# A change to a kernel

A Trainium2 kernel in raw Bass. Each change is traced through the code before it is run; then its result is given, and at the end why.

## The reference

~~~python
import numpy as np
import jax
import jax.numpy as jnp
def _softmax(x, axis=-1):
    return jax.nn.softmax(x, axis=axis)
def _gelu(x):
    return jax.nn.gelu(x, approximate=True)
def _silu(x):
    return jax.nn.silu(x)
def _sigmoid(x):
    return jax.nn.sigmoid(x)
def _layernorm(x, axis=-1, eps=1e-05):
    m = jnp.mean(x, axis=axis, keepdims=True)
    v = jnp.var(x, axis=axis, keepdims=True)
    return (x - m) / jnp.sqrt(v + eps)
def _scatter_add(tgt, idx, src, axis=0):
    return tgt.at[idx].add(src)
def _segment_sum(src, seg, n):
    return jax.ops.segment_sum(src, seg, n)
kernel_name = 'mk_cond_resid_d1_seqx_r8_a8d91d'
def setup_inputs(seed: int=0):
    np.random.seed(seed)
    _w = jnp.asarray
    def _rec_inputs():
        import jax
        import jax.numpy as jnp
        _rk = jax.random.key(seed)
        x = -0.000125 + 0.9999 * jax.random.normal(jax.random.fold_in(_rk, 1), (128, 32, 512), jnp.float32)
        _lenS = 32 - jax.random.randint(jax.random.fold_in(_rk, 7), (128,), 0, max(1, 32 // 4) + 1, jnp.int32)
        _lenS2 = 32 - jax.random.randint(jax.random.fold_in(_rk, 8), (128,), 0, max(1, 32 // 4) + 1, jnp.int32)
        itok_B_3_7 = jax.random.randint(jax.random.fold_in(_rk, 11), (128,), 3, 8, jnp.int32)
        return (x, itok_B_3_7)
    x, itok_B_3_7 = _rec_inputs()
    def _L0_cond_setup():
        import jax, jax.numpy as jnp
        import numpy as np
        MAX_LORAS, OUT, IN = (8, 512, 512)
        B, S = (4, 256)
        key = jax.random.key(seed)
        k1, k2, k3 = jax.random.split(key, 3)
        x = jax.random.normal(k1, (B, S, IN), dtype=jnp.float32)
        weight = jax.random.normal(k2, (MAX_LORAS, OUT, IN), dtype=jnp.float32) * 0.02
        adapter_ids = jax.random.randint(k3, (B,), 0, MAX_LORAS, dtype=jnp.int32)
        return {'x': x, 'weight': weight, 'adapter_ids': adapter_ids}
    _L0_cond_all = _L0_cond_setup()
    _L0_cond_in = {k: v for k, v in _L0_cond_all.items() if k in ('weight',)}
    del _L0_cond_all
    return {'x': x, 'itok_B_3_7': itok_B_3_7, 'L0_cond_weight': _L0_cond_in['weight']}
def reference(x, itok_B_3_7, L0_cond_weight):
    import jax
    import jax.numpy as jnp
    def _L0_cond_ref(x, weight, adapter_ids):
        import jax, jax.numpy as jnp
        import numpy as np
        MAX_LORAS, OUT, IN = (8, 512, 512)
        B, S = (4, 256)
        w = weight[adapter_ids]
        return jnp.einsum('bsi,boi->bso', x, w)
    x = x + _L0_cond_ref(x, L0_cond_weight, itok_B_3_7)
    return x
_drawn_inputs = setup_inputs
def setup_inputs(seed=0):
    import zlib
    import numpy as np
    out = dict(_drawn_inputs(seed))
    spreads = {}
    factors = {}
    for name, (base, spread) in spreads.items():
        noise = np.random.default_rng([zlib.crc32(name.encode()), seed]).standard_normal(out[name].shape)
        drawn = base * np.exp(spread * noise) if base else spread * noise
        out[name] = jnp.asarray(drawn.astype(out[name].dtype))
    for name, factor in factors.items():
        out[name] = (out[name] * factor).astype(out[name].dtype)
    return out
~~~

## The kernel

This version passes the check below.

~~~python
from contextlib import ExitStack
import numpy as np
import concourse.bass as bass
from concourse import mybir
from concourse.alu_op_type import AluOpType as ALU
B, S, D, ADAPTERS = 128, 32, 512, 8
P = 128
SEQS = P // S
MIN_TILES = B // SEQS
MAX_TILES = (B + ADAPTERS * (SEQS - 1)) // SEQS
SLOTS = SEQS * MAX_TILES
CHUNKS = D // P
X_BUFS = 6
XT_BUFS = 4
W_BUFS = 3
OUT_BANKS = 4
OUT_BUFS = 8
LEAD = XT_BUFS - 1
TAIL_FROM = 30
PAIR = 2
FIRST_SLOTS = 4 * SEQS
FIRST_ADAPTER = ADAPTERS - 1
FIRST_KEY = 2048
WARM = 2 * P
WARM_UPS = (8, 5, 2, 28)
NO_ROW = B * S
NO_SEQ = B
TAIL_SLOTS = SLOTS - SEQS * TAIL_FROM
KEY = ADAPTERS
MAX_KEY = B * KEY + ADAPTERS - 1 + FIRST_KEY
IN_TABLE = "the table is written from slots that the program has counted itself, all below this bound"
def routed_adapter_kernel(nc, x_t, ids, w_t, out):
    f32, f32r, bf16, i32 = (mybir.dt.float32, mybir.dt.float32r, mybir.dt.bfloat16, mybir.dt.int32)
    COPY = mybir.ActivationFunctionType.Copy
    SP_ENGINE, ACT_ENGINE = mybir.EngineType.SP, mybir.EngineType.Activation
    out_rows = out.rearrange("b s d -> (b s) d")
    ctx = ExitStack()
    with ctx:
        def sb(name, shape, dt):
            return ctx.enter_context(nc.sbuf_tensor(name, shape, dt))
        def ps(name, shape, dt):
            return ctx.enter_context(nc.psum_tensor(name, shape, dt))
        def sem(name):
            return ctx.enter_context(nc.semaphore(name))
        w_hi = sb("w_hi", [P, ADAPTERS, CHUNKS, D], f32r)
        w_lo = sb("w_lo", [P, ADAPTERS, CHUNKS, D], f32r)
        w_raw = [sb(f"w_raw{n}", [P, CHUNKS, D], f32) for n in range(W_BUFS)]
        x_raw = [sb(f"x_raw{n}", [P, SEQS, CHUNKS, S], f32) for n in range(X_BUFS)]
        xt_hi = [sb(f"xt_hi{n}", [P, CHUNKS, SEQS, S], f32r) for n in range(XT_BUFS)]
        xt_lo = [sb(f"xt_lo{n}", [P, CHUNKS, SEQS, S], f32r) for n in range(XT_BUFS)]
        out_tile = [sb(f"out_tile{n}", [P, D], f32) for n in range(OUT_BUFS)]
        row_of = sb("row_of", [P, MAX_TILES], i32)
        seq_of = sb("seq_of", [1, SLOTS], i32)
        spare = sb("spare", [1, TAIL_SLOTS], f32)
        seq_to = sb("seq_to", [1, TAIL_SLOTS], i32)
        rank_of_tile = sb("rank_of_tile", [1, MAX_TILES], i32)
        tile_count = sb("tile_count", [1, 1], i32)
        tail_count = sb("tail_count", [1, 1], i32)
        identity = sb("identity", [P, CHUNKS, P], f32)
        earlier = sb("earlier", [P, P], bf16)
        ones = sb("ones", [P, WARM], bf16)
        eights = sb("eights", [P, P], bf16)
        adapter_no = sb("adapter_no", [P, ADAPTERS], f32)
        key_base = sb("key_base", [1, ADAPTERS], bf16)
        place_no = sb("place_no", [P, SLOTS], f32)
        seq_off = sb("seq_off", [P, P], bf16)
        row_in_seq = sb("row_in_seq", [P, 1], i32)
        row_base = sb("row_base", [P, 1], f32)
        ids_i = sb("ids_i", [P, 1], i32)
        is_own = sb("is_own", [P, ADAPTERS], bf16)
        tiles_i = sb("tiles_i", [P, ADAPTERS], i32)
        sorted_key = sb("sorted_key", [1, ADAPTERS], i32)
        masked = sb("masked", [P, ADAPTERS], f32)
        own_key = sb("own_key", [P, 1], f32)
        own_rank = sb("own_rank", [P, 1], f32)
        own_rank_b = sb("own_rank_b", [P, 1], bf16)
        first_tile = sb("first_tile", [P, 1], f32)
        place = sb("place", [P, 1], f32)
        in_slot = sb("in_slot", [P, SLOTS], bf16)
        tiles_f = sb("tiles_f", [1, 1], f32)
        warm = sb("warm", [1, 1], f32)
        out_ps = [ps(f"out_ps{n}", [P, D], f32) for n in range(OUT_BANKS)]
        count_ps = ps("count_ps", [P, 3, ADAPTERS], f32)
        slot_ps = ps("slot_ps", [P, SLOTS], f32)
        table_ps = ps("table_ps", [1, FIRST_SLOTS + MAX_TILES], f32)
        warm_ps = ps("warm_ps", [P, WARM], f32)
        first_ps, rank_ps = table_ps[:, 0:FIRST_SLOTS], table_ps[:, FIRST_SLOTS:FIRST_SLOTS + MAX_TILES]
        keys, counts, earlier_own = count_ps[:, 0, :], count_ps[:, 1, :], count_ps[:, 2, :]
        ids_loaded = sem("ids_loaded")
        constants_ready = sem("constants_ready")
        identity_clean = sem("identity_clean")
        own_ready = sem("own_ready")
        counts_ready = sem("counts_ready")
        ranks_ready = sem("ranks_ready")
        slots_ready = sem("slots_ready")
        slots_summed = sem("slots_summed")
        seqs_ready = sem("seqs_ready")
        rows_ready = sem("rows_ready")
        tables_ready = sem("tables_ready")
        route_step = sem("route_step")
        x_loaded = [sem(f"x_loaded{n}") for n in range(X_BUFS)]
        w0_loaded = [sem(f"w0_loaded{c}") for c in range(CHUNKS)]
        w_loaded = [sem(f"w_loaded{n}") for n in range(W_BUFS)]
        x0_half_ready = sem("x0_half_ready")
        x_hi_ready = sem("x_hi_ready")
        x_lo_ready = sem("x_lo_ready")
        w_plus_one = sem("w_plus_one")
        w_hi_ready = sem("w_hi_ready")
        w_lo_ready = sem("w_lo_ready")
        product_ready = sem("product_ready")
        out_copied = sem("out_copied")
        stored = [sem(f"stored{n}") for n in range(OUT_BUFS)]
        tail_stored = sem("tail_stored")
        all_stored = sem("all_stored")
        CONSTANTS = {"ones": 1, "eights": 2, "adapter_no": 3, "key_base": 5, "earlier": 6, "place_no": 7, "seq_off": 8,
                     "row_in_seq": 9, "identity": 10}
        def load_rank_0(eng, chunks):
            for c in chunks:
                eng.dma_start(w_raw[0][:, c, :], w_t[FIRST_ADAPTER, :, c, :]).then_inc(w0_loaded[c], 16)
        def wait_w_loaded(eng, rank, c):
            if rank == 0:
                eng.wait_ge(w0_loaded[c], 16)
            else:
                loads_into_buffer = rank // W_BUFS + (rank % W_BUFS != 0)
                eng.wait_ge(w_loaded[rank % W_BUFS], 16 * loads_into_buffer)
        def weight_steps(t):
            if t == 0:
                return [(1, c) for c in range(CHUNKS)]
            rank, c = (t - 1) // CHUNKS + 2, (t - 1) % CHUNKS
            return [(rank, c)] if rank < ADAPTERS else []
        def values_of(engine, table, columns, highest):
            _, values = nc.values_load_multi_w_load_instructions(
                table[0:1, columns], engines=[engine], min_val=0, max_val=highest,
                skip_runtime_bounds_check_because=IN_TABLE)
            return values
        def load_x(eng, n, m, b):
            eng.dma_start(x_raw[n][:, m, :, :], x_t[bass.ds(b, 1), :, :, :].rearrange("b p c r -> (b p) c r")
                          ).then_inc(x_loaded[n], 16)
        def store(eng, n, m, b):
            eng.dma_start(out[bass.ds(b, 1), :, :].rearrange("b s d -> (b s) d"),
                          out_tile[n][S * m:S * m + S, :]).then_inc(tail_stored, 16)
        def conditional(eng, t, tiles):
            return eng.If(tiles > t)
        block = ctx.enter_context(nc.Block())
        @block.sync
        def _(sp):
            sp.dma_start(ids_i[:, :], ids.rearrange("(b o) -> b o", o=1)).then_inc(ids_loaded, 16)
            load_rank_0(sp, (0, 1))
            def load_tile(t, values):
                n = t % X_BUFS
                if t >= X_BUFS:
                    sp.wait_ge(x_lo_ready, t - X_BUFS + 1)
                for m, b in enumerate(values):
                    load_x(sp, n, m, b)
            def load_pair(t):
                values = values_of(SP_ENGINE, seq_of, slice(SEQS * t, SEQS * (t + PAIR)), NO_SEQ)
                for i in range(PAIR):
                    load_tile(t + i, values[SEQS * i:SEQS * i + SEQS])
            sp.wait_ge(seqs_ready, 1)
            first = values_of(SP_ENGINE, seq_of, slice(0, 2 * SEQS), NO_SEQ)
            load_tile(0, first[0:2])
            load_tile(1, first[SEQS:2 * SEQS])
            load_pair(2)
            sp.wait_ge(seqs_ready, 2)
            for t in range(FIRST_SLOTS // SEQS, MIN_TILES, PAIR):
                load_pair(t)
            sp.wait_ge(tables_ready, 2)
            tiles = sp.value_load(tile_count[0:1, 0:1], min_val=MIN_TILES, max_val=MAX_TILES)
            for t in range(MIN_TILES, MAX_TILES):
                with conditional(sp, t, tiles):
                    load_tile(t, values_of(SP_ENGINE, seq_of, slice(SEQS * t, SEQS * t + SEQS), NO_SEQ))
            def store_tile(t):
                at = SEQS * (t - TAIL_FROM)
                values = values_of(SP_ENGINE, seq_to, slice(at, at + 2), B + TAIL_SLOTS - 1)
                sp.wait_ge(out_copied, t + 1)
                for m, b in enumerate(values):
                    store(sp, t % OUT_BUFS, m, b)
            for t in range(TAIL_FROM, MIN_TILES):
                store_tile(t)
            for t in range(MIN_TILES, MAX_TILES):
                with conditional(sp, t, tiles):
                    store_tile(t)
            tail_tiles = sp.value_load(tail_count[0:1, 0:1], min_val=MIN_TILES - TAIL_FROM, max_val=MAX_TILES - TAIL_FROM)
            sp.wait_ge(tail_stored, tail_tiles * (16 * SEQS))
            sp.sem_inc(all_stored, 1)
        @block.gpsimd
        def _(pool):
            def iota(out_, pattern, base, per_partition):
                nc.gpsimd.iota(out_, pattern, base=base, channel_multiplier=per_partition,
                               allow_small_or_imprecise_dtypes=True).then_inc(constants_ready, 1)
            nc.gpsimd.memset(ones[:, :], 1.0).then_inc(constants_ready, 1)
            nc.gpsimd.memset(eights[:, :], float(KEY)).then_inc(constants_ready, 1)
            iota(adapter_no[:, :], [[1, ADAPTERS]], 0, 0)
            iota(key_base[:, :], [[1, ADAPTERS]], 0, 0)
            pool.wait_ge(constants_ready, CONSTANTS["key_base"] - 1)
            nc.gpsimd.memset(key_base[:, FIRST_ADAPTER:FIRST_ADAPTER + 1], float(FIRST_KEY)).then_inc(constants_ready, 1)
            nc.gpsimd.affine_select(out=earlier[:, :], in_=ones[:, 0:P], compare_op=ALU.is_ge, fill=0.0,
                                    base=-1, pattern=[[1, P]], channel_multiplier=-1).then_inc(constants_ready, 1)
            iota(place_no[:, :], [[1, SLOTS]], 0, 0)
            iota(seq_off[:, :], [[0, P]], -B, 1)
            nc.gpsimd.iota(row_in_seq[:, :], [[0, 1]], base=0, channel_multiplier=1).then_inc(constants_ready, 1)
            nc.gpsimd.memset(identity[:, :, :], 0.0).then_inc(identity_clean, 1)
            pool.wait_ge(identity_clean, 1)
            nc.gpsimd.affine_select(out=identity[:, :, :], in_=identity[:, :, :], compare_op=ALU.not_equal, fill=1.0,
                                    base=0, pattern=[[0, CHUNKS], [-1, P]], channel_multiplier=1).then_inc(constants_ready, 1)
            pool.wait_ge(rows_ready, 1)
            for t in range(TAIL_FROM):
                n = t % OUT_BUFS
                pool.wait_ge(out_copied, t + 1)
                nc.gpsimd.indirect_dma_start(
                    out=out_rows, out_offset=bass.IndirectOffsetOnAxis(ap=row_of[:, t:t + 1], axis=0),
                    in_=out_tile[n][:, :], in_offset=None,
                    bounds_check=NO_ROW - 1, oob_is_err=False).then_inc(stored[n], 16)
            for n in range(OUT_BUFS):
                pool.wait_ge(stored[n], 16 * ((TAIL_FROM - 1 - n) // OUT_BUFS + 1))
        @block.scalar
        def _(act):
            load_rank_0(act, (2, 3))
            act.wait_ge(constants_ready, CONSTANTS["ones"])
            nc.scalar.activation(warm[:, :], ones[0:1, 0:1], COPY)
            act.wait_ge(seqs_ready, 1)
            for m, b in enumerate(values_of(ACT_ENGINE, seq_of, slice(2, SEQS), NO_SEQ)):
                load_x(act, 0, m + 2, b)
            def load_rank(j):
                n = j % W_BUFS
                k = act.value_load(sorted_key[0:1, j:j + 1], min_val=0, max_val=MAX_KEY)
                if j >= W_BUFS:
                    act.wait_ge(w_lo_ready, (j - W_BUFS) * CHUNKS + CHUNKS)
                act.dma_start(w_raw[n][:, :, :], w_t[bass.ds(k & (KEY - 1), 1), :, :, :].rearrange("a p c o -> (a p) c o"),
                              cond=k >= KEY if j >= W_BUFS else None, max_dma_last_dim=4 * D).then_inc(w_loaded[n], 16)
            def x_hi_part(t, chunks):
                return nc.scalar.activation(xt_hi[t % XT_BUFS][:, chunks, :, :],
                                            x_raw[t % X_BUFS][:, :, chunks, :].rearrange("p m c r -> p c m r"), COPY)
            def split_x(t):
                act.wait_ge(x_loaded[t % X_BUFS], 16 * SEQS * (t // X_BUFS + 1))
                if t >= XT_BUFS:
                    act.wait_ge(product_ready, t - XT_BUFS + 1)
                if t == 0:
                    x_hi_part(t, slice(0, CHUNKS // 2)).then_inc(x0_half_ready, 1)
                    x_hi_part(t, slice(CHUNKS // 2, CHUNKS)).then_inc(x_hi_ready, 1)
                else:
                    x_hi_part(t, slice(0, CHUNKS)).then_inc(x_hi_ready, 1)
            def split_weight(j, c):
                act.wait_ge(w_plus_one, j + CHUNKS if j else c + 1)
                nc.scalar.activation(w_hi[:, j, c, :], w_raw[j % W_BUFS][:, c, :], COPY).then_inc(w_hi_ready, 1)
            def copy_out(t):
                n = t % OUT_BUFS
                act.wait_ge(product_ready, t + 1)
                if t >= OUT_BUFS:
                    act.wait_ge(stored[n], 16 * (t // OUT_BUFS))
                nc.scalar.activation(out_tile[n][:, :], out_ps[t % OUT_BANKS][:, :], COPY).then_inc(out_copied, 1)
            def copy_out_and_store(t):
                at = SEQS * (t - TAIL_FROM)
                values = values_of(ACT_ENGINE, seq_to, slice(at + 2, at + SEQS), B + TAIL_SLOTS - 1)
                copy_out(t)
                act.wait_ge(out_copied, t + 1)
                for m, b in enumerate(values):
                    store(act, t % OUT_BUFS, m + 2, b)
            split_weight(0, 0)
            split_weight(0, 1)
            split_weight(0, 2)
            split_x(0)
            split_weight(0, 3)
            act.wait_ge(ranks_ready, 1)
            load_rank(1)
            split_x(1)
            split_x(2)
            load_rank(2)
            for t in range(MIN_TILES - LEAD):
                split_x(t + LEAD)
                for j, c in weight_steps(t):
                    split_weight(j, c)
                copy_out(t)
                if t % CHUNKS == 1 and t // CHUNKS + W_BUFS < ADAPTERS:
                    load_rank(t // CHUNKS + W_BUFS)
            act.wait_ge(tables_ready, 2)
            tiles = act.value_load(tile_count[0:1, 0:1], min_val=MIN_TILES, max_val=MAX_TILES)
            for t in range(MIN_TILES - LEAD, MAX_TILES):
                if t + LEAD < MAX_TILES:
                    with conditional(act, t + LEAD, tiles):
                        split_x(t + LEAD)
                if t < TAIL_FROM:
                    copy_out(t)
                elif t < MIN_TILES:
                    copy_out_and_store(t)
                else:
                    with conditional(act, t, tiles):
                        copy_out_and_store(t)
        @block.vector
        def _(dve):
            steps = [0]
            def link(ins):
                steps[0] += 1
                ins.then_inc(route_step, 1)
                dve.wait_ge(route_step, steps[0])
            first, rest = slice(0, FIRST_SLOTS), slice(FIRST_SLOTS, SLOTS)
            dve.wait_ge(constants_ready, CONSTANTS["row_in_seq"])
            link(nc.vector.tensor_scalar(row_in_seq[:, :], row_in_seq[:, :], S - 1, None, ALU.bitwise_and))
            link(nc.vector.tensor_scalar(row_base[:, :], row_in_seq[:, :], float(NO_ROW), None, ALU.add))
            link(nc.vector.tensor_scalar(place_no[:, :], place_no[:, :], 1.0 / SEQS, None, ALU.mult))
            dve.wait_ge(ids_loaded, 16)
            nc.vector.tensor_scalar(is_own[:, :], adapter_no[:, :], ids_i[:, 0:1], None, ALU.is_equal).then_inc(own_ready, 1)
            dve.wait_ge(counts_ready, 1)
            nc.vector.tensor_tensor_reduce(out=masked[:, :], in0=keys, in1=is_own[:, :], scale=1.0,
                                           scalar=0.0, op0=ALU.mult, op1=ALU.add, accum_out=own_key[:, 0:1]
                                           ).then_inc(route_step, 1)
            nc.vector.tensor_scalar(tiles_i[:, :], counts, 1.0 / SEQS, 0.375, ALU.mult, ALU.add).then_inc(route_step, 1)
            steps[0] += 2
            dve.wait_ge(route_step, steps[0])
            link(nc.vector.scalar_tensor_tensor(out=masked[:, :], in0=keys, scalar=own_key[:, 0:1], in1=tiles_i[:, :],
                                                op0=ALU.is_gt, op1=ALU.mult, accum_out=first_tile[:, 0:1]))
            link(nc.vector.tensor_tensor_reduce(out=masked[:, :], in0=earlier_own, in1=is_own[:, :], scale=1.0 / SEQS,
                                                scalar=first_tile[:, 0:1], op0=ALU.mult, op1=ALU.add,
                                                accum_out=place[:, 0:1]))
            for columns in (first, rest):
                nc.vector.tensor_scalar(in_slot[:, columns], place_no[:, columns], place[:, 0:1], None,
                                        ALU.is_equal).then_inc(slots_ready, 1)
            dve.wait_ge(slots_summed, 1)
            nc.vector.tensor_scalar(seq_of[0:1, first], first_ps, float(NO_SEQ), None,
                                    ALU.add).then_inc(seqs_ready, 1)
            link(nc.vector.tensor_scalar(masked[:, :], keys, own_key[:, 0:1], None, ALU.is_gt))
            link(nc.vector.tensor_reduce(out=own_rank[:, :], in_=masked[:, :], axis=mybir.AxisListType.X, op=ALU.add))
            nc.vector.tensor_copy(own_rank_b[:, :], own_rank[:, :]).then_inc(slots_ready, 1)
            def add_one(j, chunks):
                diagonal = w_raw[j % W_BUFS][:, :, :].rearrange("p c (k o) -> p (c k) o", o=P)[
                    :, chunks.start * (CHUNKS + 1):(chunks.stop - 1) * (CHUNKS + 1) + 1:CHUNKS + 1, :]
                for c in range(chunks.start, chunks.stop):
                    wait_w_loaded(dve, j, c)
                nc.vector.tensor_tensor(diagonal, diagonal, identity[:, chunks, :], ALU.add).then_inc(w_plus_one, 1)
            def split_weight(j, c):
                dve.wait_ge(w_hi_ready, j * CHUNKS + c + 1)
                nc.vector.tensor_tensor(w_lo[:, j, c, :], w_raw[j % W_BUFS][:, c, :], w_hi[:, j, c, :].bitcast(f32),
                                        ALU.subtract).then_inc(w_lo_ready, 1)
            def split_x(t):
                dve.wait_ge(x_hi_ready, t + 1)
                nc.vector.tensor_tensor(xt_lo[t % XT_BUFS][:, :, :, :],
                                        x_raw[t % X_BUFS][:, :, :, :].rearrange("p m c r -> p c m r"),
                                        xt_hi[t % XT_BUFS][:, :, :, :].bitcast(f32), ALU.subtract).then_inc(x_lo_ready, 1)
            dve.wait_ge(constants_ready, CONSTANTS["identity"])
            for c in range(CHUNKS):
                add_one(0, slice(c, c + 1))
            dve.wait_ge(slots_summed, 3)
            nc.vector.tensor_copy(rank_of_tile[0:1, :], rank_ps).then_inc(tables_ready, 1)
            split_weight(0, 0)
            nc.vector.max(sorted_key[0:1, :], count_ps[0:1, 0, :]).then_inc(ranks_ready, 1)
            split_weight(0, 1)
            split_weight(0, 2)
            split_x(0)
            split_weight(0, 3)
            nc.vector.tensor_scalar(seq_of[0:1, rest], slot_ps[0:1, rest], float(NO_SEQ), None, ALU.add).then_inc(seqs_ready, 1)
            by_place = slot_ps[:, :].rearrange("p (t m) -> p m t", m=SEQS)
            for m in range(SEQS):
                rows = slice(S * m, S * m + S)
                last = nc.vector.tensor_scalar(row_of[rows, :], by_place[rows, m, :], float(S),
                                               row_base[rows, 0:1], ALU.mult, ALU.add)
            last.then_inc(rows_ready, 1)
            split_x(1)
            tail = slice(SLOTS - TAIL_SLOTS, SLOTS)
            link(nc.vector.scalar_tensor_tensor(out=spare[0:1, :], in0=slot_ps[0:1, tail], scalar=0.0,
                                                in1=place_no[0:1, 0:TAIL_SLOTS], op0=ALU.is_ge, op1=ALU.mult))
            link(nc.vector.tensor_scalar(spare[0:1, :], spare[0:1, :], float(SEQS), float(B), ALU.mult, ALU.add))
            link(nc.vector.tensor_tensor(seq_to[0:1, :], slot_ps[0:1, tail], spare[0:1, :], ALU.add))
            link(nc.vector.tensor_reduce(out=tiles_f[0:1, :], in_=tiles_i[0:1, :], axis=mybir.AxisListType.X, op=ALU.add))
            link(nc.vector.tensor_scalar(tail_count[0:1, :], tiles_f[0:1, :], -float(TAIL_FROM), None, ALU.add))
            nc.vector.tensor_copy(tile_count[0:1, :], tiles_f[0:1, :]).then_inc(tables_ready, 1)
            split_x(2)
            for t in range(MIN_TILES - LEAD):
                split_x(t + LEAD)
                for j, c in weight_steps(t):
                    if c == 0:
                        add_one(j, slice(0, CHUNKS))
                    split_weight(j, c)
            dve.wait_ge(tables_ready, 2)
            tiles = dve.value_load(tile_count[0:1, 0:1], min_val=MIN_TILES, max_val=MAX_TILES)
            for t in range(MIN_TILES, MAX_TILES):
                with conditional(dve, t, tiles):
                    split_x(t)
        @block.tensor
        def _(pe):
            def keep_warm(count):
                for _ in range(count):
                    nc.tensor.matmul(warm_ps[:, :], ones[:, 0:P], ones[:, :], start=True, stop=True)
            pe.wait_ge(constants_ready, CONSTANTS["ones"])
            keep_warm(WARM_UPS[0])
            pe.wait_ge(constants_ready, CONSTANTS["earlier"])
            nc.tensor.matmul(keys, ones[0:1, 0:P], key_base[:, :], start=True, stop=False)
            pe.wait_ge(own_ready, 1)
            nc.tensor.matmul(keys, eights[:, :], is_own[:, :], start=False, stop=True)
            nc.tensor.matmul(counts, ones[:, 0:P], is_own[:, :], start=True, stop=True)
            nc.tensor.matmul(earlier_own, earlier[:, :], is_own[:, :], start=True, stop=True).then_inc(counts_ready, 1)
            keep_warm(WARM_UPS[1])
            pe.wait_ge(constants_ready, CONSTANTS["seq_off"])
            pe.wait_ge(slots_ready, 1)
            nc.tensor.matmul(first_ps, seq_off[:, 0:1], in_slot[:, 0:FIRST_SLOTS], start=True, stop=True
                             ).then_inc(slots_summed, 1)
            pe.wait_ge(slots_ready, 2)
            nc.tensor.matmul(slot_ps[:, :], seq_off[:, :], in_slot[:, :], start=True, stop=True).then_inc(slots_summed, 1)
            keep_warm(WARM_UPS[2])
            pe.wait_ge(slots_ready, 3)
            nc.tensor.matmul(rank_ps, own_rank_b[:, :], in_slot[:, :].rearrange("b (t m) -> b m t", m=SEQS)[:, 0, :],
                             start=True, stop=True).then_inc(slots_summed, 1)
            keep_warm(WARM_UPS[3])
            def multiply(t, rank):
                n, k = t % OUT_BANKS, t % XT_BUFS
                def product(c, left, right, start, stop):
                    return nc.tensor.matmul(out_ps[n][:, :], left[k][:, c, :, :].rearrange("p m r -> p (m r)"),
                                            right[:, bass.ds(rank, 1), c, :].rearrange("p a o -> p (a o)"),
                                            start=start, stop=stop)
                if t >= OUT_BANKS:
                    pe.wait_ge(out_copied, t - OUT_BANKS + 1)
                if t:
                    pe.wait_ge(w_lo_ready, rank * CHUNKS + CHUNKS)
                    pe.wait_ge(x_hi_ready, t + 1)
                for c in range(CHUNKS):
                    if t == 0:
                        pe.wait_ge(w_lo_ready, rank * CHUNKS + (c + 1))
                        if c == 0:
                            pe.wait_ge(x0_half_ready, 1)
                        elif c == CHUNKS // 2:
                            pe.wait_ge(x_hi_ready, 1)
                    product(c, xt_hi, w_hi, c == 0, False)
                    product(c, xt_hi, w_lo, False, False)
                pe.wait_ge(x_lo_ready, t + 1)
                for c in range(CHUNKS):
                    last = product(c, xt_lo, w_hi, False, c == CHUNKS - 1)
                last.then_inc(product_ready, 1)
            def rank_of(t):
                return pe.value_load(rank_of_tile[0:1, t:t + 1], min_val=0, max_val=ADAPTERS - 1)
            pe.wait_ge(tables_ready, 1)
            for t in range(MIN_TILES):
                multiply(t, rank_of(t))
            pe.wait_ge(tables_ready, 2)
            tiles = pe.value_load(tile_count[0:1, 0:1], min_val=MIN_TILES, max_val=MAX_TILES)
            for t in range(MIN_TILES, MAX_TILES):
                with conditional(pe, t, tiles):
                    multiply(t, rank_of(t))
def kernel(**inputs):
    import concourse.bacc as bacc
    from concourse.bass_utils import run_bass_kernel_spmd
    x = np.asarray(inputs["x"])
    weight = np.asarray(inputs["L0_cond_weight"])
    x_t = np.zeros((B + 1, P, CHUNKS, S), x.dtype)
    x_t[:B] = x.reshape(B, S, CHUNKS, P).transpose(0, 3, 2, 1)
    w_t = np.ascontiguousarray(weight.reshape(ADAPTERS, D, CHUNKS, P).transpose(0, 3, 2, 1))
    arrays = {"in_x": x_t, "in_ids": np.ascontiguousarray(inputs["itok_B_3_7"]), "in_weight": w_t}
    nc = bacc.Bacc("TRN2", target_bir_lowering=False, num_devices=1)
    args = [nc.dram_tensor(name, a.shape, mybir.dt.from_np(a.dtype), kind="ExternalInput").ap()
            for name, a in arrays.items()]
    out = nc.dram_tensor("out", (B + TAIL_SLOTS, S, D), mybir.dt.float32, kind="ExternalOutput").ap()
    routed_adapter_kernel(nc, *args, out)
    result = run_bass_kernel_spmd(nc, [arrays], core_ids=[0])
    return np.asarray(result.results[0]["out"])[:B]
~~~

## The check

Each version is built for the chip and then run in the instruction-level simulator with its race detector on. The run must end, and the outputs must be finite and agree with the reference within bounds. A version can fail by a data race, a semaphore race, a deadlock, NaN or inf, wrong values, a read of memory that it has not written, or a refusal by the build. The simulator fills memory that was never written with NaN and refuses most reads of bytes that still belong to an earlier tile.

## Change 1, to the kernel above

~~~diff
--- before.py
+++ after.py
@@ -15,14 +15,15 @@
 W_BUFS = 3
 OUT_BANKS = 4
 OUT_BUFS = 8
-LEAD = XT_BUFS - 1
+LEAD = XT_BUFS
 TAIL_FROM = 30
 PAIR = 2
-FIRST_SLOTS = 4 * SEQS
+NEXT_SLOTS = 6 * SEQS
 FIRST_ADAPTER = ADAPTERS - 1
 FIRST_KEY = 2048
+FAR = 1000.0
 WARM = 2 * P
-WARM_UPS = (8, 5, 2, 28)
+WARM_UPS = (8, 6, 2, 18)
 NO_ROW = B * S
 NO_SEQ = B
 TAIL_SLOTS = SLOTS - SEQS * TAIL_FROM
@@ -60,14 +61,19 @@
         earlier = sb("earlier", [P, P], bf16)
         ones = sb("ones", [P, WARM], bf16)
         eights = sb("eights", [P, P], bf16)
-        adapter_no = sb("adapter_no", [P, ADAPTERS], f32)
+        adapter_no = sb("adapter_no", [P, ADAPTERS + SEQS], f32)
         key_base = sb("key_base", [1, ADAPTERS], bf16)
+        count_base = sb("count_base", [1, ADAPTERS], bf16)
+        least_tiles = sb("least_tiles", [P, ADAPTERS], f32)
+        slot_no = sb("slot_no", [P, SEQS], f32)
+        off_first = sb("off_first", [P, 1], f32)
+        in_first = sb("in_first", [P, SEQS], bf16)
         place_no = sb("place_no", [P, SLOTS], f32)
         seq_off = sb("seq_off", [P, P], bf16)
         row_in_seq = sb("row_in_seq", [P, 1], i32)
         row_base = sb("row_base", [P, 1], f32)
         ids_i = sb("ids_i", [P, 1], i32)
-        is_own = sb("is_own", [P, ADAPTERS], bf16)
+        is_own = sb("is_own", [P, ADAPTERS + SEQS], bf16)
         tiles_i = sb("tiles_i", [P, ADAPTERS], i32)
         sorted_key = sb("sorted_key", [1, ADAPTERS], i32)
         masked = sb("masked", [P, ADAPTERS], f32)
@@ -80,16 +86,21 @@
         tiles_f = sb("tiles_f", [1, 1], f32)
         warm = sb("warm", [1, 1], f32)
         out_ps = [ps(f"out_ps{n}", [P, D], f32) for n in range(OUT_BANKS)]
-        count_ps = ps("count_ps", [P, 3, ADAPTERS], f32)
+        earlier_ps = ps("earlier_ps", [P, ADAPTERS + SEQS], f32)
         slot_ps = ps("slot_ps", [P, SLOTS], f32)
-        table_ps = ps("table_ps", [1, FIRST_SLOTS + MAX_TILES], f32)
+        table_ps = ps("table_ps", [1, SEQS + MAX_TILES], f32)
         warm_ps = ps("warm_ps", [P, WARM], f32)
-        first_ps, rank_ps = table_ps[:, 0:FIRST_SLOTS], table_ps[:, FIRST_SLOTS:FIRST_SLOTS + MAX_TILES]
-        keys, counts, earlier_own = count_ps[:, 0, :], count_ps[:, 1, :], count_ps[:, 2, :]
+        first_ps, rank_ps = table_ps[:, 0:SEQS], table_ps[:, SEQS:SEQS + MAX_TILES]
+        count_ps = out_ps[OUT_BANKS - 1]
+        keys, counts = count_ps[:, 0:ADAPTERS], count_ps[:, ADAPTERS:2 * ADAPTERS]
+        earlier_own, earlier_first = earlier_ps[:, 0:ADAPTERS], earlier_ps[:, ADAPTERS:ADAPTERS + SEQS]
         ids_loaded = sem("ids_loaded")
         constants_ready = sem("constants_ready")
         identity_clean = sem("identity_clean")
         own_ready = sem("own_ready")
+        earlier_ready = sem("earlier_ready")
+        first_ready = sem("first_ready")
+        first_summed = sem("first_summed")
         counts_ready = sem("counts_ready")
         ranks_ready = sem("ranks_ready")
         slots_ready = sem("slots_ready")
@@ -112,8 +123,8 @@
         stored = [sem(f"stored{n}") for n in range(OUT_BUFS)]
         tail_stored = sem("tail_stored")
         all_stored = sem("all_stored")
-        CONSTANTS = {"ones": 1, "eights": 2, "adapter_no": 3, "key_base": 5, "earlier": 6, "place_no": 7, "seq_off": 8,
-                     "row_in_seq": 9, "identity": 10}
+        CONSTANTS = {"ones": 1, "adapter_no": 4, "earlier": 5, "seq_off": 6, "slot_no": 7, "eights": 8, "key_base": 10,
+                     "count_base": 11, "place_no": 12, "least_tiles": 14, "row_in_seq": 15, "identity": 16}
         def load_rank_0(eng, chunks):
             for c in chunks:
                 eng.dma_start(w_raw[0][:, c, :], w_t[FIRST_ADAPTER, :, c, :]).then_inc(w0_loaded[c], 16)
@@ -145,7 +156,8 @@
         @block.sync
         def _(sp):
             sp.dma_start(ids_i[:, :], ids.rearrange("(b o) -> b o", o=1)).then_inc(ids_loaded, 16)
-            load_rank_0(sp, (0, 1))
+            sp.wait_ge(constants_ready, CONSTANTS["slot_no"])
+            load_rank_0(sp, (0, 2))
             def load_tile(t, values):
                 n = t % X_BUFS
                 if t >= X_BUFS:
@@ -157,12 +169,13 @@
                 for i in range(PAIR):
                     load_tile(t + i, values[SEQS * i:SEQS * i + SEQS])
             sp.wait_ge(seqs_ready, 1)
-            first = values_of(SP_ENGINE, seq_of, slice(0, 2 * SEQS), NO_SEQ)
-            load_tile(0, first[0:2])
-            load_tile(1, first[SEQS:2 * SEQS])
+            load_tile(0, values_of(SP_ENGINE, seq_of, slice(0, 2), NO_SEQ))
+            sp.wait_ge(seqs_ready, 2)
+            load_tile(1, values_of(SP_ENGINE, seq_of, slice(SEQS, 2 * SEQS), NO_SEQ))
             load_pair(2)
-            sp.wait_ge(seqs_ready, 2)
-            for t in range(FIRST_SLOTS // SEQS, MIN_TILES, PAIR):
+            load_pair(4)
+            sp.wait_ge(seqs_ready, 3)
+            for t in range(NEXT_SLOTS // SEQS, MIN_TILES, PAIR):
                 load_pair(t)
             sp.wait_ge(tables_ready, 2)
             tiles = sp.value_load(tile_count[0:1, 0:1], min_val=MIN_TILES, max_val=MAX_TILES)
@@ -189,15 +202,22 @@
                 nc.gpsimd.iota(out_, pattern, base=base, channel_multiplier=per_partition,
                                allow_small_or_imprecise_dtypes=True).then_inc(constants_ready, 1)
             nc.gpsimd.memset(ones[:, :], 1.0).then_inc(constants_ready, 1)
+            iota(adapter_no[:, :], [[1, ADAPTERS + SEQS]], 0, 0)
+            pool.wait_ge(constants_ready, 2)
+            nc.gpsimd.memset(adapter_no[:, ADAPTERS:ADAPTERS + SEQS], float(FIRST_ADAPTER)).then_inc(constants_ready, 2)
+            nc.gpsimd.affine_select(out=earlier[:, :], in_=ones[:, 0:P], compare_op=ALU.is_ge, fill=0.0,
+                                    base=-1, pattern=[[1, P]], channel_multiplier=-1).then_inc(constants_ready, 1)
+            iota(seq_off[:, :], [[0, P]], -B, 1)
+            iota(slot_no[:, :], [[1, SEQS]], 0, 0)
             nc.gpsimd.memset(eights[:, :], float(KEY)).then_inc(constants_ready, 1)
-            iota(adapter_no[:, :], [[1, ADAPTERS]], 0, 0)
             iota(key_base[:, :], [[1, ADAPTERS]], 0, 0)
             pool.wait_ge(constants_ready, CONSTANTS["key_base"] - 1)
             nc.gpsimd.memset(key_base[:, FIRST_ADAPTER:FIRST_ADAPTER + 1], float(FIRST_KEY)).then_inc(constants_ready, 1)
-            nc.gpsimd.affine_select(out=earlier[:, :], in_=ones[:, 0:P], compare_op=ALU.is_ge, fill=0.0,
-                                    base=-1, pattern=[[1, P]], channel_multiplier=-1).then_inc(constants_ready, 1)
+            nc.gpsimd.memset(count_base[:, :], 1.5).then_inc(constants_ready, 1)
             iota(place_no[:, :], [[1, SLOTS]], 0, 0)
-            iota(seq_off[:, :], [[0, P]], -B, 1)
+            nc.gpsimd.memset(least_tiles[:, :], 0.0).then_inc(constants_ready, 1)
+            pool.wait_ge(constants_ready, CONSTANTS["least_tiles"] - 1)
+            nc.gpsimd.memset(least_tiles[:, FIRST_ADAPTER:FIRST_ADAPTER + 1], 1.0).then_inc(constants_ready, 1)
             nc.gpsimd.iota(row_in_seq[:, :], [[0, 1]], base=0, channel_multiplier=1).then_inc(constants_ready, 1)
             nc.gpsimd.memset(identity[:, :, :], 0.0).then_inc(identity_clean, 1)
             pool.wait_ge(identity_clean, 1)
@@ -215,9 +235,9 @@
                 pool.wait_ge(stored[n], 16 * ((TAIL_FROM - 1 - n) // OUT_BUFS + 1))
         @block.scalar
         def _(act):
-            load_rank_0(act, (2, 3))
             act.wait_ge(constants_ready, CONSTANTS["ones"])
             nc.scalar.activation(warm[:, :], ones[0:1, 0:1], COPY)
+            load_rank_0(act, (1, 3))
             act.wait_ge(seqs_ready, 1)
             for m, b in enumerate(values_of(ACT_ENGINE, seq_of, slice(2, SEQS), NO_SEQ)):
                 load_x(act, 0, m + 2, b)
@@ -266,19 +286,17 @@
             split_x(1)
             split_x(2)
             load_rank(2)
+            split_x(3)
             for t in range(MIN_TILES - LEAD):
+                copy_out(t)
                 split_x(t + LEAD)
                 for j, c in weight_steps(t):
                     split_weight(j, c)
-                copy_out(t)
                 if t % CHUNKS == 1 and t // CHUNKS + W_BUFS < ADAPTERS:
                     load_rank(t // CHUNKS + W_BUFS)
             act.wait_ge(tables_ready, 2)
             tiles = act.value_load(tile_count[0:1, 0:1], min_val=MIN_TILES, max_val=MAX_TILES)
             for t in range(MIN_TILES - LEAD, MAX_TILES):
-                if t + LEAD < MAX_TILES:
-                    with conditional(act, t + LEAD, tiles):
-                        split_x(t + LEAD)
                 if t < TAIL_FROM:
                     copy_out(t)
                 elif t < MIN_TILES:
@@ -286,6 +304,9 @@
                 else:
                     with conditional(act, t, tiles):
                         copy_out_and_store(t)
+                if t + LEAD < MAX_TILES:
+                    with conditional(act, t + LEAD, tiles):
+                        split_x(t + LEAD)
         @block.vector
         def _(dve):
             steps = [0]
@@ -293,32 +314,39 @@
                 steps[0] += 1
                 ins.then_inc(route_step, 1)
                 dve.wait_ge(route_step, steps[0])
-            first, rest = slice(0, FIRST_SLOTS), slice(FIRST_SLOTS, SLOTS)
-            dve.wait_ge(constants_ready, CONSTANTS["row_in_seq"])
-            link(nc.vector.tensor_scalar(row_in_seq[:, :], row_in_seq[:, :], S - 1, None, ALU.bitwise_and))
-            link(nc.vector.tensor_scalar(row_base[:, :], row_in_seq[:, :], float(NO_ROW), None, ALU.add))
-            link(nc.vector.tensor_scalar(place_no[:, :], place_no[:, :], 1.0 / SEQS, None, ALU.mult))
+            first, rest = slice(SEQS, NEXT_SLOTS), slice(NEXT_SLOTS, SLOTS)
+            dve.wait_ge(constants_ready, CONSTANTS["slot_no"])
             dve.wait_ge(ids_loaded, 16)
             nc.vector.tensor_scalar(is_own[:, :], adapter_no[:, :], ids_i[:, 0:1], None, ALU.is_equal).then_inc(own_ready, 1)
+            link(nc.vector.tensor_scalar(off_first[:, :], ids_i[:, 0:1], float(FIRST_ADAPTER), FAR, ALU.not_equal, ALU.mult))
+            dve.wait_ge(earlier_ready, 1)
+            nc.vector.scalar_tensor_tensor(out=in_first[:, :], in0=earlier_first, scalar=off_first[:, 0:1], in1=slot_no[:, :],
+                                           op0=ALU.add, op1=ALU.is_equal).then_inc(first_ready, 1)
             dve.wait_ge(counts_ready, 1)
-            nc.vector.tensor_tensor_reduce(out=masked[:, :], in0=keys, in1=is_own[:, :], scale=1.0,
+            nc.vector.tensor_tensor_reduce(out=masked[:, :], in0=keys, in1=is_own[:, 0:ADAPTERS], scale=1.0,
                                            scalar=0.0, op0=ALU.mult, op1=ALU.add, accum_out=own_key[:, 0:1]
                                            ).then_inc(route_step, 1)
-            nc.vector.tensor_scalar(tiles_i[:, :], counts, 1.0 / SEQS, 0.375, ALU.mult, ALU.add).then_inc(route_step, 1)
+            dve.wait_ge(constants_ready, CONSTANTS["least_tiles"])
+            dve.wait_ge(first_summed, 1)
+            nc.vector.tensor_scalar(seq_of[0:1, 0:SEQS], first_ps, float(NO_SEQ), None, ALU.add).then_inc(seqs_ready, 1)
+            nc.vector.scalar_tensor_tensor(out=tiles_i[:, :], in0=counts, scalar=1.0 / SEQS, in1=least_tiles[:, :],
+                                           op0=ALU.mult, op1=ALU.max).then_inc(route_step, 1)
             steps[0] += 2
             dve.wait_ge(route_step, steps[0])
-            link(nc.vector.scalar_tensor_tensor(out=masked[:, :], in0=keys, scalar=own_key[:, 0:1], in1=tiles_i[:, :],
-                                                op0=ALU.is_gt, op1=ALU.mult, accum_out=first_tile[:, 0:1]))
-            link(nc.vector.tensor_tensor_reduce(out=masked[:, :], in0=earlier_own, in1=is_own[:, :], scale=1.0 / SEQS,
-                                                scalar=first_tile[:, 0:1], op0=ALU.mult, op1=ALU.add,
+            nc.vector.scalar_tensor_tensor(out=masked[:, :], in0=keys, scalar=own_key[:, 0:1], in1=tiles_i[:, :],
+                                           op0=ALU.is_gt, op1=ALU.mult, accum_out=first_tile[:, 0:1]
+                                           ).then_inc(route_step, 1)
+            nc.vector.tensor_scalar(place_no[:, :], place_no[:, :], 1.0 / SEQS, None, ALU.mult).then_inc(route_step, 1)
+            steps[0] += 2
+            dve.wait_ge(route_step, steps[0])
+            link(nc.vector.tensor_tensor_reduce(out=masked[:, :], in0=earlier_own, in1=is_own[:, 0:ADAPTERS],
+                                                scale=1.0 / SEQS, scalar=first_tile[:, 0:1], op0=ALU.mult, op1=ALU.add,
                                                 accum_out=place[:, 0:1]))
-            for columns in (first, rest):
-                nc.vector.tensor_scalar(in_slot[:, columns], place_no[:, columns], place[:, 0:1], None,
-                                        ALU.is_equal).then_inc(slots_ready, 1)
+            nc.vector.tensor_scalar(in_slot[:, :], place_no[:, :], place[:, 0:1], None, ALU.is_equal).then_inc(slots_ready, 1)
+            link(nc.vector.tensor_scalar(masked[:, :], keys, own_key[:, 0:1], None, ALU.is_gt))
             dve.wait_ge(slots_summed, 1)
-            nc.vector.tensor_scalar(seq_of[0:1, first], first_ps, float(NO_SEQ), None,
+            nc.vector.tensor_scalar(seq_of[0:1, first], slot_ps[0:1, first], float(NO_SEQ), None,
                                     ALU.add).then_inc(seqs_ready, 1)
-            link(nc.vector.tensor_scalar(masked[:, :], keys, own_key[:, 0:1], None, ALU.is_gt))
             link(nc.vector.tensor_reduce(out=own_rank[:, :], in_=masked[:, :], axis=mybir.AxisListType.X, op=ALU.add))
             nc.vector.tensor_copy(own_rank_b[:, :], own_rank[:, :]).then_inc(slots_ready, 1)
             def add_one(j, chunks):
@@ -336,18 +364,20 @@
                 nc.vector.tensor_tensor(xt_lo[t % XT_BUFS][:, :, :, :],
                                         x_raw[t % X_BUFS][:, :, :, :].rearrange("p m c r -> p c m r"),
                                         xt_hi[t % XT_BUFS][:, :, :, :].bitcast(f32), ALU.subtract).then_inc(x_lo_ready, 1)
+            nc.vector.max(sorted_key[0:1, :], keys[0:1, :]).then_inc(ranks_ready, 1)
             dve.wait_ge(constants_ready, CONSTANTS["identity"])
             for c in range(CHUNKS):
                 add_one(0, slice(c, c + 1))
-            dve.wait_ge(slots_summed, 3)
+            split_weight(0, 0)
+            dve.wait_ge(slots_summed, 2)
             nc.vector.tensor_copy(rank_of_tile[0:1, :], rank_ps).then_inc(tables_ready, 1)
-            split_weight(0, 0)
-            nc.vector.max(sorted_key[0:1, :], count_ps[0:1, 0, :]).then_inc(ranks_ready, 1)
             split_weight(0, 1)
             split_weight(0, 2)
             split_x(0)
             split_weight(0, 3)
             nc.vector.tensor_scalar(seq_of[0:1, rest], slot_ps[0:1, rest], float(NO_SEQ), None, ALU.add).then_inc(seqs_ready, 1)
+            link(nc.vector.tensor_scalar(row_in_seq[:, :], row_in_seq[:, :], S - 1, None, ALU.bitwise_and))
+            link(nc.vector.tensor_scalar(row_base[:, :], row_in_seq[:, :], float(NO_ROW), None, ALU.add))
             by_place = slot_ps[:, :].rearrange("p (t m) -> p m t", m=SEQS)
             for m in range(SEQS):
                 rows = slice(S * m, S * m + S)
@@ -364,6 +394,7 @@
             link(nc.vector.tensor_scalar(tail_count[0:1, :], tiles_f[0:1, :], -float(TAIL_FROM), None, ALU.add))
             nc.vector.tensor_copy(tile_count[0:1, :], tiles_f[0:1, :]).then_inc(tables_ready, 1)
             split_x(2)
+            split_x(3)
             for t in range(MIN_TILES - LEAD):
                 split_x(t + LEAD)
                 for j, c in weight_steps(t):
@@ -383,20 +414,21 @@
             pe.wait_ge(constants_ready, CONSTANTS["ones"])
             keep_warm(WARM_UPS[0])
             pe.wait_ge(constants_ready, CONSTANTS["earlier"])
+            pe.wait_ge(own_ready, 1)
+            nc.tensor.matmul(earlier_ps[:, :], earlier[:, :], is_own[:, :], start=True, stop=True).then_inc(earlier_ready, 1)
+            pe.wait_ge(constants_ready, CONSTANTS["count_base"])
+            own = is_own[:, 0:ADAPTERS]
             nc.tensor.matmul(keys, ones[0:1, 0:P], key_base[:, :], start=True, stop=False)
-            pe.wait_ge(own_ready, 1)
-            nc.tensor.matmul(keys, eights[:, :], is_own[:, :], start=False, stop=True)
-            nc.tensor.matmul(counts, ones[:, 0:P], is_own[:, :], start=True, stop=True)
-            nc.tensor.matmul(earlier_own, earlier[:, :], is_own[:, :], start=True, stop=True).then_inc(counts_ready, 1)
+            nc.tensor.matmul(keys, eights[:, :], own, start=False, stop=True)
+            nc.tensor.matmul(counts, ones[0:1, 0:P], count_base[:, :], start=True, stop=False)
+            nc.tensor.matmul(counts, ones[:, 0:P], own, start=False, stop=True).then_inc(counts_ready, 1)
+            pe.wait_ge(first_ready, 1)
+            nc.tensor.matmul(first_ps, seq_off[:, 0:1], in_first[:, :], start=True, stop=True).then_inc(first_summed, 1)
             keep_warm(WARM_UPS[1])
-            pe.wait_ge(constants_ready, CONSTANTS["seq_off"])
             pe.wait_ge(slots_ready, 1)
-            nc.tensor.matmul(first_ps, seq_off[:, 0:1], in_slot[:, 0:FIRST_SLOTS], start=True, stop=True
-                             ).then_inc(slots_summed, 1)
-            pe.wait_ge(slots_ready, 2)
             nc.tensor.matmul(slot_ps[:, :], seq_off[:, :], in_slot[:, :], start=True, stop=True).then_inc(slots_summed, 1)
             keep_warm(WARM_UPS[2])
-            pe.wait_ge(slots_ready, 3)
+            pe.wait_ge(slots_ready, 2)
             nc.tensor.matmul(rank_ps, own_rank_b[:, :], in_slot[:, :].rearrange("b (t m) -> b m t", m=SEQS)[:, 0, :],
                              start=True, stop=True).then_inc(slots_summed, 1)
             keep_warm(WARM_UPS[3])
@@ -408,12 +440,14 @@
                                             start=start, stop=stop)
                 if t >= OUT_BANKS:
                     pe.wait_ge(out_copied, t - OUT_BANKS + 1)
+                elif t == OUT_BANKS - 1:
+                    pe.wait_ge(ranks_ready, 1)
                 if t:
                     pe.wait_ge(w_lo_ready, rank * CHUNKS + CHUNKS)
                     pe.wait_ge(x_hi_ready, t + 1)
                 for c in range(CHUNKS):
                     if t == 0:
-                        pe.wait_ge(w_lo_ready, rank * CHUNKS + (c + 1))
+                        pe.wait_ge(w_lo_ready, c + 1)
                         if c == 0:
                             pe.wait_ge(x0_half_ready, 1)
                         elif c == CHUNKS // 2:
@@ -426,8 +460,9 @@
                 last.then_inc(product_ready, 1)
             def rank_of(t):
                 return pe.value_load(rank_of_tile[0:1, t:t + 1], min_val=0, max_val=ADAPTERS - 1)
+            multiply(0, 0)
             pe.wait_ge(tables_ready, 1)
-            for t in range(MIN_TILES):
+            for t in range(1, MIN_TILES):
                 multiply(t, rank_of(t))
             pe.wait_ge(tables_ready, 2)
             tiles = pe.value_load(tile_count[0:1, 0:1], min_val=MIN_TILES, max_val=MAX_TILES)
~~~

### Trace

1. Diff in order.
   - Constants: LEAD 3→4, NEXT_SLOTS = 24, FAR, WARM_UPS.
   - SBUF: adapter_no and is_own grow to 12 columns. New: count_base, least_tiles, slot_no, off_first, in_first.
   - PSUM: count_ps becomes out_ps[3]; earlier_ps is new; table_ps is [1, 4+38].
   - Semaphores: earlier_ready, first_ready, first_summed are new; CONSTANTS is renumbered.
   - SP: wait before the rank-0 loads, chunks (0,2); tile 0 on seqs_ready 1, tiles 1–5 on 2, the rest on 3.
   - Pool: constants reordered, one increment by 2.
   - ACT: chunks (1,3); split_x(3) in the prologue; copy_out before split_x(t+4).
   - DVE: early route for tile 0; max moved earlier; row_in_seq arithmetic moved later; split_x(3) added.
   - PE: earlier matmul first, counts seeded with 1.5, multiply(0,0) static, ranks_ready wait at t=3.

2. Space. PSUM holds 4 out banks + earlier, slot, table, warm = 8 banks. SBUF large buffers: 64+64+24+12+16+16+2 = 198 KiB plus about 4 KiB of small ones, against about 208 usable. Growth is under 200 bytes of payload. This fits.

3. Does the Pool count match CONSTANTS? ones 1; iota adapter_no 2; memset `then_inc(constants_ready, 2)` 4; earlier 5; seq_off 6; slot_no 7; eights 8; key_base iota 9, memset 10; count_base 11; place_no 12; least_tiles 13 then 14; row_in_seq 15; identity 16. All match. The internal waits are 2, 9 and 13, each the value of the iota or memset being overwritten. `earlier` reads ones after the wait for 2, so ones is complete.

4. Is an increment by 2 on a compute instruction legal? The Trainium skill's overview says compute semaphores increment by 1. It describes no refusal by the builder, and then_inc takes a value. If the increment were taken as 1, the identity wait of 16 would stop at 15 and hang. The printed code treats the amount as an ordinary argument, so this stays a residual risk rather than a demonstrated fault.

5. Are constants written before first use?
   - DVE waits 7 before is_own and in_first (slot_no 7, adapter_no 4).
   - PE waits 5 for earlier, then 11, which covers seq_off 6, eights 8, key_base 10 and count_base 11.
   - DVE waits 14 before least_tiles and place_no.
   - The old row_in_seq wait is gone; `dve.wait_ge(constants_ready, CONSTANTS["identity"])` (16) comes before the moved arithmetic, and row_in_seq is 15.

6. Values for tile 0. is_own[:,8:12] is ids==7. earlier_first[b,m] is the count of earlier sequences of adapter 7. off_first is 0 for adapter 7 and 1000 otherwise. in_first therefore places the first four sequences of adapter 7 in slots 0..3. first_ps sums b−128; adding 128 gives the sequence, or 128 where none matches, which is the zero row of x_t. The general route agrees: adapter 7 has key 2048+8c, so first_tile = 0 and place = earlier/4, and its rank is 0. multiply(0, 0) uses the weight loaded from FIRST_ADAPTER.

7. Tile counts. (c + 1.5)/4 equals the old c/4 + 0.375, exact in fp32. The maximum with least_tiles forces one tile for adapter 7 when it is empty; worst 37 + 1 = 38 = MAX_TILES. An empty tile 0 has row_of ≥ 4096, which the indirect store skips.

8. Written bits in bank 3. keys starts, keys accumulates and finishes, then counts starts and clears bits for the bank without clearing data, then counts accumulates on its own columns, whose bits were just set. The PSUM page says that only bits are cleared, so finished keys survive. rank_ps starts in table_ps after slots_ready 2, which DVE raises after its read of first_ps, so neither data nor bank conflicts.

9. Does multiply(3) overwrite keys too early? Readers of bank 3 on DVE, in order: own_key, tiles_i, first_tile, masked is_gt, max. max is last and raises ranks_ready; PE has `elif t == OUT_BANKS - 1: pe.wait_ge(ranks_ready, 1)`. VectorE is strict FIFO, and the earlier readers were also waited on through route_step before max: 2, 3, 4 and 7. Closed by that wait.

10. route_step: off_first 1; own_key and tiles_i 2, 3 (`steps[0] += 2`); first_tile and place_no 4, 5; place 6; masked 7; own_rank 8. in_slot reads place after 6 and scaled place_no after 5. All increments come from DVE. The counter agrees.

11. First handshake cycle? PE: earlier → counts → waits first_ready. DVE: own_ready → waits earlier_ready → in_first raises first_ready → waits counts_ready → first_summed. PE raises counts without needing DVE beyond own_ready. slots_summed is now 1 for slot_ps and 2 for rank_ps, and slots_ready is 1, 2; waits match. No cycle.

12. seqs_ready: writes of columns 0:4, 4:24, 24:152 raise 1, 2, 3. SP reads 0:2 at 1 and ACT 2:4 at 1; SP reads 4:24 (tiles 1–5) at 2; range(6, 32, 2) follows at 3. Tile 0 still gets four loads of 16 on x_loaded[0]. Reads of written columns do not overlap later writes.

13. LEAD = 4 with four XT buffers: is there a deadlock? Prologue splits tiles 0–3. Step t on ACT: copy_out(t) waits product t+1; split_x(t+4) waits product t+1, already met. DVE step t waits x_hi_ready t+5, so step-t weights come only after multiply(t). Rank 1 is complete at step 0, rank r at step 4(r−1). The first tile of rank r must then be at least 4(r−1)+1. Rank 1 begins at tile ≥ 1, guaranteed by least_tiles. With ids 3..7, the four other adapters are sorted descending; about 25 each gives about 7 tiles, so rank 2 begins near 14 (needs 5), rank 3 near 21 (needs 9). Even 1 + 5 per rank gives 6 and 11. No cycle.

14. Weight buffers: t=1 loads rank 3 after w_lo_ready 4; t=5 loads rank 4 after 8; rank 3 is split at t=5..8. add_one precedes ACT's split at the same step and needs only ACT's earlier split_x. Closed.

15. End: ACT loops t=28..37, splitting 32..37 after each copy_out; DVE's first loop ends with split_x(31), then 32..37 conditional. x_raw reuse still waits x_lo_ready t−5. PE t=32 waits out_copied 29 and x_hi_ready 33, which follow copy_out(28). For t=37, ACT splits after copy_out(33). Nothing waits forward.

16. Operands: each new scalar_tensor_tensor has one PSUM and one SBUF tensor input; in_first's pointer scalar starts at partition 0. GpSimd touches SBUF only. multiply(0)'s w_lo waits c+1 equal rank 0's values, and its bank 0 is unused before.

17. Weighing: the riskiest new access is the reuse of out_ps[3] for counts, closed by ranks_ready at t=3. Left over is the increment by 2, whose arithmetic is consistent throughout. The forecast is a pass.

Verdict before the run: it passes the check (chance of passing: 80 in 100).

### Result

The version passed the check. It also gave the right result on a Trainium2 chip.

## Why change 1 passed

A near version failed with a data race:

~~~text
RaceCondition: Single-core race (core 0)
READ(least_tiles) without proper synchronization with prior op WRITE(least_tiles) which is Pool instruction #17, but this READ is only synchronized with Pool instructions through #15.
Prior Instruction I-1378 :  PL Memset out=[dt.float32@least_tiles_set:[[8, 128], [1, 8]]] mode=Const constant=0  update:S[constants_ready]++1
[cut]
~~~

From that version to this one (the hunks that bear on the fault; 6 others are left out):

~~~diff
--- before.py
+++ after.py
@@ -327,4 +327,5 @@
                                            scalar=0.0, op0=ALU.mult, op1=ALU.add, accum_out=own_key[:, 0:1]
                                            ).then_inc(route_step, 1)
+            dve.wait_ge(constants_ready, CONSTANTS["least_tiles"])
             dve.wait_ge(first_summed, 1)
             nc.vector.tensor_scalar(seq_of[0:1, 0:SEQS], first_ps, float(NO_SEQ), None, ALU.add).then_inc(seqs_ready, 1)
~~~

The constants now arrive in stages, so the easiest break is a DVE read ahead of its Pool writer. `tiles_i` takes `in1=least_tiles[:, :]`, written by two Pool memsets that bring `constants_ready` to 13 and 14. Before that point DVE has waited itself only for `slot_no` (7). Through `counts_ready` it inherits the PE's wait for `count_base` (11). Neither covers 13 or 14. `dve.wait_ge(constants_ready, CONSTANTS["least_tiles"])` does.

The near version lacks exactly that line. Its message names `READ(least_tiles)` against Pool instruction #17, a memset of constant 0 over eight columns, with the read synchronized only through #15. That agrees with an inherited wait that stops short; that #15 is the `count_base` memset is likely, not shown. The deciding rule comes from the message together with the code: an earlier count on a semaphore does not order a later Pool write.

The same wait covers `place_no` (12), which DVE scales afterwards; the near version likely left that open too, but stopped first (not run). In the kernel before the change, DVE began with a wait for `row_in_seq`, then after all the constants it used up to that point.

The borrowed bank `out_ps[3]` is held separately, by `ranks_ready` at t = 3.

The trace in hindsight. Step 5 decided it: "DVE waits 14 before least_tiles and place_no", which is the line the near version lacked. Step 17 ranked the reuse of `out_ps[3]` as the riskiest place instead; its close by `ranks_ready` holds.

Step 14 is false where it says add_one "needs only ACT's earlier split_x": `add_one` also calls `wait_w_loaded(dve, j, c)`, so it needs the weight DMA. The conclusion stands, since rank 3 is loaded by ACT at t = 1 and added at t = 5.

Recounting 198 KiB, eight PSUM banks, constants 1 to 16, route steps 1 to 8 and rank starts 5 and 9 confirms them. Step 4's doubt over an increment by 2 is settled: this version built, passed and ran correctly on the chip. Its hypothetical is false in one detail: with an increment of 1, the count would be 8 after the `key_base` iota, so Pool would hang at its own wait for 9 (`CONSTANTS["key_base"] - 1`), and the count would never reach 15.

To carry over. When one early wait for all constants is split into staged waits, list for each moved or new VectorE read the exact semaphore count of its last GpSimd writer, and check that a direct or inherited wait reaches that count before the read.
